# A change to a kernel

A Trainium2 kernel in Tile. Each change is traced through the code before it is run; then its result is given, and at the end why.

## The inputs

The reference program's inputs, by name, type and shape:

~~~text
x: float32 [6250, 256]
src: int32 [200000]
dst: int32 [200000]
edge_attr_3: float32 [200000, 3]
L0_gnn_W: float32 [256, 256]
L0_gnn_a_src: float32 [8, 32]
L0_gnn_a_dst: float32 [8, 32]
L0_gnn_edge_W: float32 [256, 3]
L0_gnn_edge_b: float32 [256]
L0_gnn_bias: float32 [256]
L0_mix_Wq: float32 [256, 256]
L0_mix_bq: float32 [256]
L0_mix_Wk: float32 [256, 256]
L0_mix_bk: float32 [256]
L0_mix_Wv: float32 [256, 256]
L0_mix_bv: float32 [256]
L0_mix_Wo: float32 [256, 256]
L0_mix_bo: float32 [256]
L0_mix_W1: float32 [256, 1024]
L0_mix_b1: float32 [1024]
L0_mix_W2: float32 [1024, 256]
L0_mix_b2: float32 [256]
L0_mix_ln1_g: float32 [256]
L0_mix_ln1_b: float32 [256]
L0_mix_ln2_g: float32 [256]
L0_mix_ln2_b: float32 [256]
L0_ffn_W1: float32 [256, 1024]
L0_ffn_b1: float32 [1024]
L0_ffn_Wg: float32 [1024, 8]
L0_ffn_bg: float32 [8]
L0_ffn_Wd: float32 [8, 1024, 256]
L0_ffn_bd: float32 [8, 256]
~~~

## The kernel

This version passes the check below. Parts that the changes do not touch are left out, as marked.

~~~python
import numpy as np
import concourse.bass as bass
import concourse.tile as tile
from concourse import mybir
from concourse.bass import ds
F32 = mybir.dt.float32
FR = mybir.dt.float32r
F16 = mybir.dt.float16
BF = mybir.dt.bfloat16
I32 = mybir.dt.int32
AF = mybir.ActivationFunctionType
ALU = mybir.AluOpType
AX = mybir.AxisListType
ET = mybir.EngineType
N = 6250
D = 256
NT = 49
NP = NT * 128
E = 200000
NG = 98
NGP = 104
NCP = NGP * 16
ROWC = 13
NSUB = 2 * NG
TROW = 264
TPAD = 6400
SENT = N
BIG = 1.0e30
WG = tuple(int(np.ceil(11.1 * (g + 1) / NG)) + 2 for g in range(NG))
WMAX = max(WG)
WIN = 113
AOFF = WIN - 1
ADUM = 6400
AROWS = ADUM + 256
COMB = ((74, 98), (50, 74), (23, 50), (10, 23), (0, 10))
NB = len(COMB)
PAIRS = tuple(((0,) if p == 24 else (47 - 2 * p, 48 - 2 * p)) for p in range(25))
MB = ((0, 10), (10, 18), (18, 23), (23, 24), (24, 25))
MBG = tuple(g0 for g0, _ in COMB)
MROW = tuple(128 * PAIRS[p1 - 1][0] for _, p1 in MB)
ROUND = ((0, 10), (10, 20), (20, 25))
RT = tuple(sum(len(PAIRS[p]) for p in range(*r)) for r in ROUND)
REG = tuple(128 * (t + 1) for t in RT)
NSLOT = tuple(t + 7 for t in RT)
XROW = 1282
HID = 1024
NEXP = 8
def rows_of(v):
    return np.ascontiguousarray(np.repeat(v.reshape((4, 4) + v.shape[1:]).swapaxes(0, 1).reshape(v.shape), 8, axis=0))
# ... lines 50 to 83 left out
COFF, CONSTS = host_consts()
# ... lines 85 to 172 left out
class Plan:
    LAT = dict(T=500, S=400, V=300, P=200, D=0)
    switch = 1300
    def __init__(self, kinds):
        self.free, self.jobs, self.events = {}, [], {}
        self.kinds = kinds
        self.slots = {n: 0 for names in kinds.values() for n in names}
        self.n, self.new, self.used, self.log = 0, [], {}, None
        self.table = "e"
        self.got = {k: names[0] for k, names in kinds.items()}
    def spawn(self, job, rank, at=0):
        self.n += 1
        self.jobs.append(dict(job=job, rank=(rank, self.n), base=at, top=at, want=None, dead=False))
# ... lines 186 to 276 left out
class K:
    def __init__(self, ctx, nc, tc, A, out):
        self.ctx, self.nc, self.tc, self.A, self.out = ctx, nc, tc, A, out
        ec = ctx.enter_context
        self.cst = ec(tc.tile_pool(name="cst", bufs=1))
        self.ps = ec(tc.tile_pool(name="ps", bufs=1, space=bass.MemoryType.PSUM))
        self.dr = ec(tc.tile_pool(name="dr", bufs=1, space=bass.MemoryType.DRAM))
        self.plan = Plan(dict(zh=["zh0", "zh1"], aT=["aT0", "aT1"], nu=["nu"], sm=["s0", "s1", "s2"], d=["s1", "s2"], tl=["tl0", "tl1", "tl2"]))
    def c(self, name):
        lo, hi = COFF[name]
        return self.cs[:, lo:hi]
    def bank(self, name):
        return self.ps.tile([128, 512], F32, name=self.plan.got[name], bufs=1)
    def split(self, src, hi, lo, n):
        yield "S", 90 + n
        self.nc.scalar.activation(hi, src, AF.Copy)
        yield "V", 70 + 1.05 * n
        self.nc.vector.tensor_tensor(lo, src, hi.bitcast(F32) if hi.dtype == FR else hi, op=ALU.subtract)
    def rstd(self, wk, out, var, n, name):
        nc = self.nc
        v = wk.tile([128, n], F32, name=name + "_v")
        y = wk.tile([128, n], F32, name=name + "_y")
        t = wk.tile([128, n], F32, name=name + "_t")
# ... lines 300 to 303 left out
        yield "S", 130
        nc.scalar.activation(y, y, AF.Exp, scale=-0.5)
        yield "V", 80
        nc.vector.tensor_tensor(t, y, y, op=ALU.mult)
# ... lines 308 to 311 left out
    def first(self, wk):
        nc, A, cst, dr = self.nc, self.A, self.cst, self.dr
        V, S = nc.vector, nc.scalar
        S.preload_act_table_set("natural_log_exp_and_others")
        self.cs = cst.tile([128, CONSTS.shape[1]], F32, name="cs")
        self.ones = cst.tile([128, 128], F32, name="ones")
        V.memset(self.ones, 1.0)
        self.rs = cst.tile([128, NT], F32, name="rs")
        self.nmr = cst.tile([128, NT], F32, name="nmr")
        self.tab = dr.tile([TPAD, TROW], F32, name="tab")
        self.xt = dr.tile([NT, 128, 512], F32, name="xt")
        self.acc = dr.tile([AROWS, 264], F32, name="acc")
        self.fp = dr.tile([NSUB, 264], F32, name="fp")
        self.at = dr.tile([NGP, 36, 512], F32, name="at")
        self.grec = dr.tile([128, NGP, 56], I32, name="grec")
        self.reld = dr.tile([NCP * 128], F16, name="reld")
        self.mrow = dr.tile([NCP, 386], BF, name="mrow")
        self.mrefd = dr.tile([128, NG + 1, 2], F32, name="mrefd")
        self.base = dr.tile([NP, D], F32, name="base")
        self.iow = cst.tile([128, WMAX, 2], F16, name="iow")
        self.rel2 = cst.tile([128, NSUB], F32, name="rel2")
        self.mref = cst.tile([128, NG + 1, 2], F32, name="mref")
        self.flag = cst.tile([1, 1], I32, name="flag")
        self.est = cst.tile([128, 4, D], FR, name="estk")
        self.ad = cst.tile([128, 2], F32, name="ad")
        self.invs = cst.tile([128, 1], F32, name="invs")
        self.on2 = cst.tile([96, 256], FR, name="on2")
        self.wdd = dr.tile([NEXP, 128, 4096], F16, name="wdd")
        self.reg = [dr.tile([NEXP * REG[r] + 128, XROW], F32, name=f"reg{r}") for r in range(len(ROUND))]
        self.jk = cst.tile([128, 256], F32, name="junk")
        self.sw, self.sh, self.yi = (cst.tile([128, 1], F32, name=k) for k in ("sw", "shd", "yi"))
    def p_weights(self, wk):
        nc, A = self.nc, self.A
        V, S, PE = nc.vector, nc.scalar, nc.tensor
        W = wk.tile([128, 2, D], F32, name="Wn", bufs=1)
        WT = wk.tile([128, 2, D], F32, name="WTn", bufs=1)
        acol = wk.tile([128, 2, 2], F32, name="acol", bufs=1)
# ... lines 349 to 353 left out
        sq = wk.tile([128, 512], F32, name="sq", bufs=1)
        ss = wk.tile([128, 2], F32, name="ss", bufs=1)
        Wf = W.rearrange("p a b -> p (a b)")
        yield "V", 600
        V.scalar_tensor_tensor(sq, Wf, 1.0, Wf, op0=ALU.mult, op1=ALU.mult, accum_out=ss[:, 0:1])
        yield "V", 80
        sq2 = wk.tile([128, 2], F32, name="sq2", bufs=1)
        V.scalar_tensor_tensor(sq2, acol[:, 0, :], 1.0, acol[:, 0, :], op0=ALU.mult, op1=ALU.mult, accum_out=ss[:, 1:2])
        ab = wk.tile([128, 2, 8], F32, name="ab", bufs=1)
# ... lines 363 to 366 left out
        t = wk.tile([128, 4], F32, name="p2t", bufs=1)
        b = wk.tile([128, 1], I32, name="p2b", bufs=1)
        sc = wk.tile([128, 1], F32, name="sc", bufs=1)
# ... lines 370 to 376 left out
        S.activation(t[:, 3:4], t[:, 2:3], AF.Ln)
        S.activation(t[:, 3:4], t[:, 3:4], AF.Exp, scale=0.5)
        for j in range(2):
            yield "V", 80
            V.tensor_scalar(ab[:, j, :], self.c("hm")[:, 8 * j:8 * j + 8], acol[:, 0, j:j + 1], None, op0=ALU.mult)
        yield "V", 300
        V.tensor_single_scalar(b, t[:, 3:4].bitcast(I32), 0x7F800000, op=ALU.bitwise_and)
        V.tensor_scalar(self.invs, b.bitcast(F32), 2.0 ** -14, None, op0=ALU.mult)
        V.reciprocal(sc, self.invs)
        we = wk.tile([128, 2, 264], F32, name="we", bufs=1)
        for m in range(2):
# ... lines 388 to 396 left out
        self.weh = wk.tile([128, 2, 264], FR, name="weh", bufs=1)
        self.wel = wk.tile([128, 2, 264], FR, name="wel", bufs=1)
        yield from self.split(we, self.weh, self.wel, 528)
        yield ("set", "we")
    def p_stats(self, wk):
        nc, V = self.nc, self.nc.vector
        for b in range(7):
            if b >= 3:
                yield ("ev", [("tab", t) for t in range(7 * b - 21, 7 * b - 14)])
            x = wk.tile([128, 7, D], F32, name="x7", bufs=3)
            yield "D", 600, "i"
            nc.sync.dma_start(x, self.A["x"][896 * b:896 * b + 896, :].rearrange("(k p) f -> p k f", p=128))
            yield ("set", ("x", b), 4000)
            self.plan.spawn(self.p_batch(wk, b, x), b)
    def p_batch(self, wk, b, x):
        V = self.nc.vector
        yield ("ev", ("x", b))
        st = wk.tile([128, 7, 2], F32, name="st", bufs=3)
        bs = wk.tile([128, 7, 6], F32, name="bs", bufs=3)
# ... lines 416 to 421 left out
        sl = slice(7 * b, 7 * b + 7)
# ... lines 423 to 427 left out
    def p_tile(self, wk, t, x):
        nc = self.nc
        V, S, PE = nc.vector, nc.scalar, nc.tensor
        yield ("get", "tl")
        xn = wk.tile([128, D], F32, name="xn", bufs=3)
        yield "S", 310
        S.activation(xn, x, AF.Identity, bias=self.nmr[:, t:t + 1], scale=self.rs[:, t:t + 1])
        yield ("get", "zh")
        pt = self.bank("zh")
# ... lines 437 to 439 left out
        xb = wk.tile([128, 2, 2, 128], FR, name="xb", bufs=3)
# ... lines 441 to 454 left out
        row = wk.tile([128, TROW], F32, name="row", bufs=3)
# ... lines 456 to 462 left out
    def p_encoder(self, wk):
        nc, A = self.nc, self.A
        V, S = nc.vector, nc.scalar
        est = wk.tile([128, D], F32, name="est", bufs=1)
        esa = wk.tile([128, D], F32, name="esa", bufs=1)
# ... lines 468 to 473 left out
        eh = wk.tile([128, D], FR, name="eh", bufs=1)
        el = wk.tile([128, D], F32, name="el", bufs=1)
        yield "V", 340
        V.tensor_tensor(est, est, esa, op=ALU.add)
# ... lines 478 to 485 left out
    def p_index(self, wk):
        nc, A = self.nc, self.A
        V, S, P = nc.vector, nc.scalar, nc.gpsimd
        dci = wk.tile([128, 6 * ROWC], I32, name="dci", bufs=1)
        cfs = wk.tile([128, NSUB], I32, name="cfs", bufs=1)
        sbr = wk.tile([128, NSUB], I32, name="sbr", bufs=1)
        pms = wk.tile([128, NSUB], F32, name="pms", bufs=1)
        wl = wk.tile([128, ROWC], F32, name="wl", bufs=1)
        nb, nm = NB - 1, len(MBG) - 1
        bi = wk.tile([1, 2 * nb + nm], I32, name="bi", bufs=1)
# ... lines 496 to 502 left out
        self.id16 = self.cst.tile([128, 128], F16, name="id16")
        yield "V", 100
        V.tensor_copy(self.id16, self.c("ident"))
        yield ("set", "ix", 4000)
        yield ("ev", "ix")
        yield "V", 900
        V.memset(self.mref, 0.0)
        V.tensor_copy(self.iow, self.c("iota")[:, 0:WMAX, None].to_broadcast([128, WMAX, 2]))
        V.tensor_tensor(self.rel2, sbr, cfs, op=ALU.subtract)
        V.tensor_tensor(self.rel2, self.rel2, pms, op=ALU.subtract)
        on2 = self.ones[0:96, 0:1].to_broadcast([96, 256])
        V.tensor_scalar(self.on2, on2, 1.0, None, op0=ALU.mult)
        z = wk.tile([128, 264], F32, name="z264", bufs=1)
# ... lines 516 to 519 left out
        dc = wk.tile([128, 6, ROWC], F32, name="dcf", bufs=1)
        tmp = wk.tile([128, 4, 2, ROWC], F32, name="tmpb", bufs=1)
# ... lines 522 to 532 left out
        bf = wk.tile([1, 2 * nb + nm], F32, name="bf", bufs=1)
# ... lines 534 to 540 left out
    def p_block(self, wk, t):
        nc, A = self.nc, self.A
        V, S, P = nc.vector, nc.scalar, nc.gpsimd
        bk = wk.tile([128, 528], I32, name="m_x", bufs=2)
        gr = wk.tile([128, 8, 56], I32, name="m_qp", bufs=2)
        ar = wk.tile([96, 512], F32, name="m_y", bufs=2)
# ... lines 547 to 558 left out
        rq = wk.tile([128, 128], F16, name="m_rq", bufs=1)
        mt = wk.tile([128, 386], BF, name="m_xn", bufs=1)
        yield "V", 200
        V.tensor_tensor(rq, di, dc(3), op=ALU.subtract)
# ... lines 563 to 567 left out
        eq = wk.tile([128, 2, 8, 16], F32, name="m_at", bufs=1)
# ... lines 569 to 572 left out
        V.tensor_tensor(eq, eq, self.c("side").rearrange("p (n c) -> p n c", n=2)[:, :, None, :].to_broadcast([128, 2, 8, 16]), op=ALU.mult)
        vm = gr[:, :, 32:48].bitcast(BF).rearrange("p g (n c) -> p n g c", n=2)
        yield "V", 200
        V.tensor_scalar(vm, eq, BIG, -BIG, op0=ALU.mult, op1=ALU.add)
# ... lines 577 to 590 left out
        ne = wk.tile([128, 128], F32, name="n_jk", bufs=1)
        yield "V", 200
        V.scalar_tensor_tensor(ne[:, 0:127], di[:, 1:128], 0.0, di[:, 0:127], op0=ALU.add, op1=ALU.is_lt, accum_out=self.bad[:, t:t + 1])
        hl = wk.tile([96, 2, 512], FR, name="m_xT", bufs=1)
# ... lines 595 to 601 left out
    def p_blocks(self, wk, ts):
# ... lines 603 to 606 left out
        if ts[-1] == 0:
            yield ("ev", [("pb", t) for t in range(ROWC)])
            V = self.nc.vector
# ... lines 610 to 619 left out
    def prologue(self, mx):
        self.dc = mx.tile([128, 6 * ROWC], I32, name="dc", bufs=1)
        self.bad = self.cst.tile([128, 20], F32, name="bad")
        with self.tc.tile_pool(name="su", bufs=2, side="right") as wk:
# ... lines 624 to 632 left out
    def edge_pools(self, wk, mx):
        self.wk = wk
        self.ld, self.gt, self.st, self.oh, self.gi = {}, {}, {}, {}, {}
        self.npair = 0
        self.at4 = [self.wk.tile([128, 512], FR, name=f"at4{k}", bufs=1) for k in range(2)]
        z = mx.tile([128, 264], F32, name="m_x1", bufs=1)
        self.nc.vector.memset(z, 0.0)
        self.nc.scalar.dma_start(self.acc.rearrange("(p a) f -> p a f", p=128), z[:, None, :].to_broadcast([128, AROWS // 128, 264]))
        for t in self.at4:
            self.nc.vector.tensor_scalar(t, self.ones[:, 0:1].to_broadcast([128, 512]), self.c("one2"), None, op0=ALU.mult)
    def e_loads(self):
        nc, wk = self.nc, self.wk
        t3 = self.tab.bitcast(F16).rearrange("n (s f) -> s n f", s=2)[:, :, 0:256]
        for i in range(NG):
# ... lines 647 to 653 left out
            rb = wk.tile([128, 2048], F16, name="rb", bufs=2)
            mk = wk.tile([128, 386], BF, name="mk", bufs=3)
            hw = wk.tile([128, 4, 256], F16, name="hw", bufs=2)
# ... lines 657 to 668 left out
    def e_index(self):
        for i in range(NG):
            g = NG - 1 - i
            yield ("ev", ("pb", g // 8))
            if i >= 6:
                yield ("ev", [("sx", i - 6), ("st", i - 6, 0), ("st", i - 6, 1)])
            gi = self.wk.tile([128, 56], I32, name="gi", bufs=6)
            yield "D", 600, "i"
            self.nc.sync.dma_start(gi, self.grec[:, g, :])
            self.gi[i] = gi
            yield ("set", ("gi", i), 2300)
    def e_gather(self):
        nc, wk = self.nc, self.wk
        for i in range(NG):
            yield ("ev", ("gi", i))
            for s in (1, 0):
# ... lines 685 to 687 left out
                G = wk.tile([128, 8, TROW], F32, name="G", bufs=6)
# ... lines 689 to 711 left out
    def e_done(self, i, n):
        yield ("ev", [("pr", k) for k in range(n - 7, n + 1)])
        yield ("set", ("sc", i))
    def e_pair(self, i, q, j, n):
        nc, wk = self.nc, self.wk
        V, S, PE = nc.vector, nc.scalar, nc.tensor
        at4, rb, mk, hw, _ = self.ld[i]
        if j == 0:
            oht = wk.tile([128, 512], F16, name="oht", bufs=2)
            self.oh[i, q] = oht
            yield "V", 263
            V.tensor_scalar(oht.rearrange("p (c e) -> p c e", c=4), rb.rearrange("p (c q e) -> p q c e", c=4, q=4)[:, q], self.c("p64"), None, op0=ALU.is_equal)
            yield ("set", ("oh", i, q))
        else:
            yield ("ev", ("oh", i, q))
            oht = self.oh.pop((i, q))
        at = self.st[i]
        hs = wk.tile([128, 512], F32, name="hs", bufs=2)
# ... lines 730 to 740 left out
        pr = wk.tile([128, 512], F32, name="pr", bufs=3)
# ... lines 742 to 749 left out
    def e_softmax(self, i, prs):
        nc, wk = self.nc, self.wk
        g = NG - 1 - i
        V, S, PE = nc.vector, nc.scalar, nc.tensor
        mk, gi = self.ld[i][2], self.ld[i][4]
        rc = gi[:, 16:32].bitcast(F16).rearrange("p (c z) -> p c z", z=2)
        vm = gi[:, 32:48].bitcast(BF)
        W = WG[g]
        if i >= 2:
            yield ("ev", [("ag", i - 2, 0), ("ag", i - 2, 1)])
        msk = wk.tile([128, 16, W, 2], F16, name="msk", bufs=2)
# ... lines 761 to 763 left out
        sp = wk.tile([128, 2, 4, 4, 8], F16, name="sp", bufs=1)
# ... lines 765 to 771 left out
        at = self.st.pop(i)
# ... lines 773 to 775 left out
        a1 = wk.tile([128, 128], F32, name="a1", bufs=1)
# ... lines 777 to 779 left out
        aT = wk.tile([128, 128], F32, name="a3")
        yield "V", 202
        V.scalar_tensor_tensor(aT, a1, 0.2, a1, op0=ALU.mult, op1=ALU.max)
        th = wk.tile([128, 2], F32, name="th")
        jk = wk.tile([128, 256], F32, name="jk", bufs=1)
# ... lines 785 to 787 left out
        tm = wk.tile([128, 2, 16], F32, name="tm")
# ... lines 789 to 794 left out
        cc = wk.tile([128, 2], F32, name="cc")
# ... lines 796 to 799 left out
        f = wk.tile([128, 128], F32, name="f")
        yield "V", 263
        V.tensor_tensor_scan(f, mk[:, 0:128], aT, cc[:, 0:1], op0=ALU.add, op1=ALU.max)
        m = wk.tile([128, 128], F32, name="m")
        yield "V", 263
        V.tensor_tensor_scan(m[:, 127::-1], mk[:, 128:0:-1], f[:, 127::-1], cc[:, 1:2], op0=ALU.add, op1=ALU.max)
        d = wk.tile([128, 128], F32, name="f")
        yield "V", 202
        V.tensor_tensor(d, aT, m, op=ALU.subtract)
        yield "S", 100, "i"
        S.activation(self.mref[:, g, :], m[:, 0:128:127], AF.Copy)
        ex = wk.tile([128, 128], F32, name="ex")
        yield "S", 293, "", "e"
        S.activation(ex, d, AF.Exp, scale=self.invs)
        yield ("get", "sm")
        xp = self.bank("sm")
        yield "T", 120
        PE.transpose(xp[:, 0:128], ex, self.c("ident"))
        eh = wk.tile([128, 128], F16, name="eh")
        el = wk.tile([128, 128], F16, name="el")
# ... lines 820 to 825 left out
        sh = wk.tile([128, 16, W, 8], F16, name="sh", bufs=1)
        sl = wk.tile([128, 16, W, 8], F16, name="sl", bufs=1)
# ... lines 828 to 835 left out
    def e_aggregate(self, i, s, msk, eh, el, sh, sl):
        nc, wk = self.nc, self.wk
        V, S, PE = nc.vector, nc.scalar, nc.tensor
# ... lines 839 to 841 left out
        G = self.gt[i, s].bitcast(F16)
        W = WG[g]
        KW = W * n
        ext = wk.tile([128, 2, 128], F32, name="ext")
        oh = wk.tile([128, 128], F32, name="oh")
        sq = wk.tile([128, 128], F32, name="sq", bufs=1)
        yield "S", 480, "i"
        S.activation(sq[:KW, :WIN], self.c("iota")[:KW, :WIN], AF.Square, bias=self.rel2[:KW, j:j + 1])
        S.activation(oh[:KW, :WIN], sq[:KW, :WIN], AF.Relu, bias=self.ones[:KW, 0:1], scale=-1.0)
        yield ("get", "sm")
        dn = self.bank("sm")
# ... lines 853 to 857 left out
        dS = wk.tile([8, 128], F32, name="dS")
# ... lines 859 to 861 left out
        for h in range(2):
            yield ("get", "nu")
            nu = self.ps.tile([128, 8, W, 4], F32, name="nu", bufs=1)
# ... lines 865 to 880 left out
        rw = wk.tile([128, 264], F32, name="rw")
# ... lines 882 to 886 left out
        yield "T", 455
        PE.matmul(pw[0:WIN, 0:264], oh[:KW, 0:WIN], rw[:KW], start=True, stop=True)
        ws = wk.tile([128, 264], F32, name="ws")
        yield "S", 275
# ... lines 891 to 900 left out
    def edges(self):
        pl = self.plan
        pl.spawn(self.e_index(), 0)
        pl.spawn(self.e_loads(), 0)
        pl.spawn(self.e_gather(), 0)
        pl.spawn(self.e_scores(), 0)
    def c_batch(self, wk, b):
        nc, A = self.nc, self.A
        V, S, PE, P = nc.vector, nc.scalar, nc.tensor, nc.gpsimd
# ... lines 910 to 915 left out
        ei = wk.tile([64, 4], I32, name="c_ei", bufs=1)
        er = wk.tile([64, 64], I32, name="c_er", bufs=1)
        TR = wk.tile([64, 264], F32, name="c_T", bufs=1)
        FR_ = wk.tile([64, 264], F32, name="c_F", bufs=1)
        rt = wk.tile([64, 2, 8], F32, name="c_rt", bufs=1)
# ... lines 921 to 932 left out
        ef = wk.tile([64, 4], F32, name="c_ef", bufs=1)
        u = wk.tile([64, 8], F32, name="c_u", bufs=1)
        ix = wk.tile([64, 2], I32, name="c_ix", bufs=1)
# ... lines 936 to 948 left out
        V.tensor_scalar(u[:nb, 5:6], u[:nb, 5:6], self.c("pcol")[:nb], None, op0=ALU.add)
        V.tensor_copy(ix[:nb], u[:nb, 4:6])
        yield "P", 1040
        P.indirect_dma_start(out=FR_[:nb], out_offset=None, in_=self.acc, in_offset=bass.IndirectOffsetOnAxis(ap=ix[:nb, 0:1], axis=0))
        yield ("set", ("cf", b), 2500)
        c8 = wk.tile([64, 8], F32, name="c_c8", bufs=1)
        dg = wk.tile([64, 8, 64], F32, name="c_dg", bufs=1)
        EQ = wk.tile([64, 64], F32, name="c_EQ", bufs=1)
        ea = wk.tile([64, 64], F32, name="c_ea", bufs=1)
# ... lines 958 to 968 left out
        M = wk.tile([64, 8], F32, name="c_M", bufs=1)
# ... lines 970 to 977 left out
        yield "S", 130, "", "e"
        S.activation(rt[:nb], rt[:nb], AF.Exp, scale=self.invs[:nb])
        yield "V", 80
        V.tensor_scalar(rt[:nb, 1, :], rt[:nb, 1, :], u[:nb, 0:1], None, op0=ALU.mult)
# ... lines 982 to 996 left out
        yield "P", 1040
        P.indirect_dma_start(out=self.acc, out_offset=bass.IndirectOffsetOnAxis(ap=ix[:nb, 1:2], axis=0), in_=ro[:nb], in_offset=None)
        yield ("set", ("cb", b), 2500)
    def m_weight(self, wk, src, hi, lo, n):
        stg = wk.tile([128, 2048], F32, name="big", bufs=1)
        yield "D", 600
        self.nc.sync.dma_start(stg[:, 0:n], src)
        yield ("set", ("mw", id(hi)), 3000)
        yield ("ev", ("mw", id(hi)))
        st = stg[:, 0:n]
        yield "S", 90 + 0.9 * n
        self.nc.scalar.activation(hi, st, AF.Copy)
        yield "V", 70 + 1.05 * n
        self.nc.vector.tensor_tensor(lo, st, hi.bitcast(F32), op=ALU.subtract)
    def m_prep(self, wk):
        nc, A, V, S, PE, P = self.nc, self.A, self.nc.vector, self.nc.scalar, self.nc.tensor, self.nc.gpsimd
        yield ("ev", "blocks")
        self.wb = wk.tile([128, 2, 2048], FR, name="m_wb", bufs=1)
# ... lines 1015 to 1018 left out
        br = wk.tile([128, 2048], F32, name="big", bufs=1)[0:96, 0:512]
        self.brow = wk.tile([96, 512], FR, name="m_brow", bufs=1)
# ... lines 1021 to 1029 left out
        V.tensor_tensor(br, br, self.brow.bitcast(F32), op=ALU.subtract)
        V.tensor_scalar(br, br, self.c("r1")[0:96], None, op0=ALU.mult)
        V.scalar_tensor_tensor(self.brow, self.brow.bitcast(F32), self.c("r0")[0:96], br, op0=ALU.mult, op1=ALU.add)
        self.kvacc = wk.tile([128, 2, 129], F32, name="m_x1", bufs=1)
        vt = wk.tile([128, 2, 2, 129], F32, name="m_y2", bufs=1)
# ... lines 1035 to 1045 left out
        self.kvm = wk.tile([128, 2, 132], F32, name="m_kvm", bufs=1)
# ... lines 1047 to 1051 left out
        wqo = wk.tile([128, 2, 2, 2, 256], FR, name="m_wqo", bufs=1)
# ... lines 1053 to 1058 left out
        self.w2 = wk.tile([128, 8, 256], F32, name="m_w2", bufs=1)
        self.b1 = wk.tile([128, 8], F32, name="m_b1", bufs=1)
        self.lnr = wk.tile([128, 4, 256], F32, name="m_lnr", bufs=1)
        lnc = wk.tile([128, 4], F32, name="m_lnc", bufs=1)
        stg = wk.tile([128, 2048], F32, name="big", bufs=1)
# ... lines 1064 to 1074 left out
        for j in range(2):
            sj = stg[:, 1024 * j:1024 * j + 1024]
            yield "S", 1100
            S.activation(self.w1[0][:, j], sj, AF.Copy, scale=lnc[:, j:j + 1])
            yield "V", 1200
            V.scalar_tensor_tensor(self.w1[1][:, j], sj, lnc[:, j:j + 1], self.w1[0][:, j].bitcast(F32), op0=ALU.mult, op1=ALU.subtract)
# ... lines 1081 to 1097 left out
    def m_a(self, wk, t):
        nc = self.nc
        V, S, PE = nc.vector, nc.scalar, nc.tensor
        xa = wk.tile([128, 2, 2, 128], FR, name="m_xb", bufs=2)
# ... lines 1102 to 1114 left out
        r = wk.tile([128, 256], F32, name="m_r", bufs=2)
        yield "S", 275
        S.activation(r, d[:, 0:256], AF.Relu, scale=-1.0)
        yield "S", 310, "", "e"
        S.activation(r, r, AF.Exp, scale=-1.0)
        kp = wk.tile([128, 256], F32, name="m_qp", bufs=2)
        yield "V", 335
# ... lines 1122 to 1128 left out
        K = min(128, N - 128 * t)
# ... lines 1130 to 1137 left out
    def norm(self, wk, y, sm, nt, bits=False):
        V, S = self.nc.vector, self.nc.scalar
        jk = self.jk
        q = wk.tile([128, 6, 2], F32, name="n_q", bufs=4)
# ... lines 1142 to 1149 left out
        if bits:
            i = lambda k: a(k).bitcast(I32)
            yield "V", 70
            V.tensor_single_scalar(i(2), i(1), 1, op=ALU.arith_shift_right)
            yield "V", 70
            V.tensor_scalar(i(2), i(2), -1.0, float(0x5F3759DF), op0=ALU.mult, op1=ALU.add)
        else:
            yield "S", 400, "", "e"
            S.activation(a(2), a(1), AF.Ln)
            S.activation(a(2), a(2), AF.Exp, scale=-0.5)
        for o in (2, 2, 4) if bits else (4,):
            yield "V", 70
# ... lines 1162 to 1167 left out
        V.tensor_tensor(a(5), a(4), a(0), op=ALU.mult)
        return q
    def m_loads(self, wk):
        for p in range(25):
# ... lines 1172 to 1174 left out
            xb = wk.tile([128, 2, 512], FR, name="m_xb", bufs=2)
# ... lines 1176 to 1179 left out
            x = wk.tile([128, 2, 256], F32, name="m_x", bufs=2)
# ... lines 1181 to 1184 left out
    def m_b(self, wk, p):
        nc = self.nc
        V, S, PE, P = nc.vector, nc.scalar, nc.tensor, nc.gpsimd
        nt, t0 = len(PAIRS[p]), PAIRS[p][0]
# ... lines 1189 to 1193 left out
        qp = wk.tile([128, 2, 256], F32, name="m_qp", bufs=2)
        for m in range(2):
# ... lines 1196 to 1204 left out
            r = wk.tile([128, 256], F32, name="m_r", bufs=2)
            yield "S", 275
            S.activation(r[:, 0:n], d[:, 0:n], AF.Relu, scale=-1.0)
            yield "S", 310, "", "e"
            S.activation(r[:, 0:n], r[:, 0:n], AF.Exp, scale=-1.0)
            yield "V", 335
            V.scalar_tensor_tensor(qp[:, m, 0:n], d[:, 0:n], 0.0, r[:, 0:n], op0=ALU.max, op1=ALU.add)
            yield ("put", "d")
        y = wk.tile([128, 2, 256], F32, name="m_y", bufs=2)
        sm = wk.tile([128, 2], F32, name="m_sm", bufs=4)
        for t in range(nt):
# ... lines 1216 to 1220 left out
            z = wk.tile([128, 2, 4], F32, name="m_z", bufs=2)
# ... lines 1222 to 1224 left out
            yield "V", 80
            V.reciprocal(z, z)
            at = wk.tile([128, 256], F32, name="m_at", bufs=1)
            yield "V", 340
# ... lines 1229 to 1235 left out
            aT = wk.tile([128, 2, 2, 128], FR, name="m_aT", bufs=1)
# ... lines 1237 to 1252 left out
        for t in range(nt):
            yield "S", 310
            S.activation(y[:, t], y[:, t], AF.Identity, bias=q[:, 5, t:t + 1], scale=q[:, 4, t:t + 1])
        if p >= 1:
            yield ("ev", ("w1", p - 1))
# ... lines 1258 to 1263 left out
        xT = wk.tile([128, 2, 2, 256], FR, name="m_xT", bufs=1)
# ... lines 1265 to 1269 left out
        x1 = wk.tile([128, 2, 256], F32, name="m_x1", bufs=1)
        yield "V", 70 + 265 * nt
        V.tensor_tensor(x1[:, 0:nt], y[:, 0:nt], g2(0), op=ALU.mult)
        hid = wk.tile([128, 8, 256], F32, name="big", bufs=1)
        def first(m):
            d = self.bank("d")
            yield "T", 670, "i"
            k = 0
            for j in range(2):
                for s, w in three:
                    PE.matmul(d[:, 0:n], self.w1[w][:, j, 128 * m:128 * m + 128], xT[:, s, j, 0:n], start=(k == 0), stop=(k == 5))
                    k += 1
            yield ("mark", m)
            return d
# ... lines 1284 to 1297 left out
        y = wk.tile([128, 2, 256], F32, name="m_y2", bufs=1)
        sm = wk.tile([128, 2], F32, name="m_sm", bufs=4)
        for t in range(nt):
# ... lines 1301 to 1306 left out
            yield "V", 340
            V.scalar_tensor_tensor(y[:, t], d[:, 0:256], 1.0, x1[:, t], op0=ALU.mult, op1=ALU.add, accum_out=sm[:, t:t + 1])
            yield ("put", "d")
        yield ("set", ("w2", p))
# ... lines 1311 to 1313 left out
        for t in range(nt):
            yield "S", 310
            S.activation(y[:, t], y[:, t], AF.Identity, bias=q[:, 5, t:t + 1], scale=q[:, 4, t:t + 1])
        yield "V", 70 + 265 * nt
        V.tensor_tensor(y[:, 0:nt], y[:, 0:nt], g2(1), op=ALU.mult)
# ... lines 1319 to 1323 left out
    def pow2(self, wk, s, sq, name):
        nc, V, S = self.nc, self.nc.vector, self.nc.scalar
        inv = wk.tile([128, 1], F32, name=name + "_i", bufs=1)
        t = wk.tile([128, 1], F32, name=name + "_t", bufs=1)
        b = wk.tile([128, 1], I32, name=name + "_b", bufs=1)
# ... lines 1329 to 1331 left out
        S.activation(t, t, AF.Ln)
        S.activation(t, t, AF.Exp, scale=0.5)
        yield "V", 300
        V.tensor_single_scalar(b, t.bitcast(I32), 0x7F800000, op=ALU.bitwise_and)
        V.tensor_scalar(inv, b.bitcast(F32), 2.0 ** -13, None, op0=ALU.mult)
        V.reciprocal(s, inv)
        return inv
    def x_weights(self, wk):
        nc, A = self.nc, self.A
        V, S, PE = nc.vector, nc.scalar, nc.tensor
        sq = wk.tile([128, 26], F32, name="x_sq", bufs=1)
        b = wk.tile([128, 16], F32, name="x_b", bufs=1)
        yield "D", 600
        nc.sync.dma_start(b[:, 0:8], A["fb1"])
        for e in range(9):
            stg = wk.tile([128, 2048], F32, name="m_w2", bufs=1)
            jk = wk.tile([128, 2048], F32, name="m_wqo", bufs=1)
# ... lines 1349 to 1352 left out
            for j in range(2):
                yield "S", 1050, "i"
                S.activation(jk[:, 0:1024], stg[:, 1024 * j:1024 * j + 1024], AF.Square, accum_out=sq[:, 2 * e + j:2 * e + j + 1], scale=1.0 if e < 8 else 32.0)
        yield "V", 100
        V.scalar_tensor_tensor(b[:, 8:16], b[:, 0:8], 2.0, b[:, 0:8], op0=ALU.mult, op1=ALU.mult, accum_out=sq[:, 18:19])
# ... lines 1358 to 1361 left out
        t = wk.tile([128, 2], F32, name="x_t", bufs=1)
# ... lines 1363 to 1369 left out
        V.tensor_tensor(self.yi, wi, hi, op=ALU.mult)
        for e in range(8):
            stg = wk.tile([128, 2048], F32, name="m_w2", bufs=1)
            h = wk.tile([128, 2, 2048], F16, name="m_wqo", bufs=1)
# ... lines 1374 to 1377 left out
            for j in range(2):
                sl = slice(1024 * j, 1024 * j + 1024)
                yield "S", 1050, "i"
                S.activation(h[:, 0, sl], stg[:, sl], AF.Copy, scale=self.sw)
                yield "V", 1200
                V.scalar_tensor_tensor(h[:, 1, sl], stg[:, sl], self.sw, h[:, 0, sl], op0=ALU.mult, op1=ALU.subtract)
            yield "D", 600
            nc.sync.dma_start(self.wdd[e], h.rearrange("p s f -> p (s f)"))
        zr = wk.tile([128, 2048], F32, name="m_w2", bufs=1)
        yield "V", 1400
        V.memset(zr[:, 0:XROW], 0.0)
        V.memset(zr[:, 1280:1281], 1.0e9)
        yield "D", 600
        for r in range(len(ROUND)):
            nc.sync.dma_start(self.reg[r][NEXP * REG[r]:NEXP * REG[r] + 128], zr[:, 0:XROW])
        yield ("set", "wd", 3000)
    def x_prep(self, close):
        nc, A = self.nc, self.A
        V, S, PE = nc.vector, nc.scalar, nc.tensor
# ... lines 1397 to 1399 left out
        pool = self.tc.tile_pool(name="xm", bufs=1, side="right")
        wk = pool.__enter__()
        fw = wk.tile([128, 2, 2048], FR, name="x_fw")
        stg = wk.tile([128, 2048], F32, name="x_H", bufs=2)
        self.fb1 = wk.tile([128, 8], F32, name="x_b1")
        self.fwg = wk.tile([128, 8, 32], F32, name="x_wg")
        self.fbg = wk.tile([128, 8], F32, name="x_bg")
        self.tok = wk.tile([128, NT], F32, name="x_tok")
# ... lines 1408 to 1412 left out
        nc.sync.dma_start(self.tok, A["tokid"])
        yield ("set", "xl", 3000)
        yield ("ev", "xl")
        for j in range(2):
            sj = slice(1024 * j, 1024 * j + 1024)
            yield "S", 1050, "i"
            S.activation(fw[:, 0, sj], stg[:, sj], AF.Copy)
            yield "V", 1150
            V.tensor_tensor(fw[:, 1, sj], stg[:, sj], fw[:, 0, sj].bitcast(F32), op=ALU.subtract)
        self.fw1 = [fw[:, s].rearrange("p (j f) -> p j f", j=2) for s in range(2)]
        self.triB = wk.tile([128, 128], BF, name="x_tri")
        self.onB = wk.tile([128, 128], BF, name="x_on")
        self.run = wk.tile([128, len(ROUND), 8], F32, name="x_run")
        yield "V", 360
        V.tensor_copy(self.triB, self.c("tri"))
        V.tensor_copy(self.onB, self.ones)
        V.memset(self.run, 0.0)
        yield ("set", "xp")
        for b, (p0, p1) in enumerate(MB):
            yield ("ev", ("cb", b))
            for p in range(p0, p1):
                yield ("ev", ("b", p))
                if p >= 3:
                    yield ("ev", ("x1", p - 3))
                yield ("spawn", self.x_first(wk, p), 2000 + p)
        yield ("ev", "xdone")
        pool.__exit__(None, None, None)
    def x_rounds(self, close):
        nc = self.nc
        yield ("ev", ["mixed", "wd"])
        close()
        pool = self.tc.tile_pool(name="xs", bufs=1)
        wk = pool.__enter__()
        self.wd = wk.tile([128, 8, 2, 8, 256], F16, name="s_wd")
        for e in range(8):
            yield "D", 600
            nc.sync.dma_start(self.wd[:, e].rearrange("p s m c -> p (s m c)"), self.wdd[e])
        yield ("set", "xw", 4000)
        yield ("ev", ["xp", "xw"])
        for r in range(len(ROUND)):
            yield from self.x_slots(wk, r)
        yield ("ev", [("xs", n) for n in range(sum(NSLOT))])
        yield ("set", "xdone")
        pool.__exit__(None, None, None)
    def x_first(self, wk, p):
        nc = self.nc
        V, S, PE, P = nc.vector, nc.scalar, nc.tensor, nc.gpsimd
        nt, t0 = len(PAIRS[p]), PAIRS[p][0]
        n = 128 * nt
        rd = next(r for r in range(len(ROUND)) if p < ROUND[r][1])
        run = self.run[:, rd]
        ac = wk.tile([128, 2, 264], F32, name="x_ac", bufs=3)
        bs = wk.tile([128, 2, 256], F32, name="x_bs", bufs=3)
        yield "D", 1200
        r0 = AOFF + 128 * t0
        nc.sync.dma_start(ac[:, 0:nt], self.acc[r0:r0 + n].rearrange("(t p) f -> p t f", p=128))
        nc.sync.dma_start(bs[:, 0:nt], self.base[128 * t0:128 * t0 + n].rearrange("(t p) f -> p t f", p=128))
        yield ("set", ("xa", p), 2500)
        yield ("ev", ("xa", p))
        r = wk.tile([128, 2, 8], F32, name="x_r", bufs=2)
        yield "V", 80
        V.tensor_scalar(r[:, 0:nt], ac[:, 0:nt, 256:264], 1e-10, None, op0=ALU.max)
        yield "V", 80
        V.reciprocal(r[:, 0:nt], r[:, 0:nt])
        yield "V", 80
        V.tensor_scalar(r[:, 0:nt], r[:, 0:nt], self.invs, None, op0=ALU.mult)
        yield "V", 70 + 265 * nt
        x2 = ac[:, :, 0:256]
        V.tensor_tensor(x2[:, 0:nt].rearrange("p t (h e) -> p t h e", h=8), x2[:, 0:nt].rearrange("p t (h e) -> p t h e", h=8), r[:, 0:nt, :, None].to_broadcast([128, nt, 8, 32]), op=ALU.mult)
        sm = wk.tile([128, 2], F32, name="x_sm", bufs=4)
        for t in range(nt):
            yield "V", 340
            V.scalar_tensor_tensor(x2[:, t], x2[:, t], 1.0, bs[:, t], op0=ALU.mult, op1=ALU.add, accum_out=sm[:, t:t + 1])
        nq = yield from self.norm(wk, x2, sm, nt, True)
        xn = bs
        for t in range(nt):
            yield "S", 310
            S.activation(xn[:, t], x2[:, t], AF.Identity, bias=nq[:, 5, t:t + 1], scale=nq[:, 4, t:t + 1])
        if p >= 2:
            yield ("ev", ("xT", p - 2))
        yield ("get", "d")
        d = self.bank("d")
        yield "T", 450
# ... lines 1496 to 1498 left out
        xT = wk.tile([128, 2, 2, 256], FR, name="x_xT", bufs=2)
        yield from self.split(d[:, 0:2 * n].rearrange("p (j c) -> p j c", j=2), xT[:, 0, :, 0:n], xT[:, 1, :, 0:n], 2 * n)
        yield ("put", "d")
        if p >= 2:
            yield ("ev", ("xh", p - 2))
        Hh = wk.tile([128, 2, 8, 128], F16, name="x_Hh", bufs=2)
        Hl = wk.tile([128, 2, 8, 128], F16, name="x_Hl", bufs=2)
        Hf = wk.tile([128, 2048], F32, name="x_H", bufs=2).rearrange("p (m c) -> p m c", m=8)
        def first(m):
            d = self.bank("d")
            yield "T", 670, "i"
            k = 0
            for j in range(2):
                for s, w in ((0, 0), (0, 1), (1, 0)):
                    PE.matmul(d[:, 0:n], self.fw1[w][:, j, 128 * m:128 * m + 128], xT[:, s, j, 0:n], start=(k == 0), stop=(k == 5))
                    k += 1
            yield ("mark", m)
            return d
        ahead = None
        for m in range(8):
            if ahead is None:
                yield ("get", "d")
                ahead = yield from first(m)
            d, ahead = ahead, None
            if m < 7 and (yield ("try", "d")):
                ahead = yield from first(m + 1)
            yield "S", 310, m, "g"
            S.activation(Hf[:, m, 0:n], d[:, 0:n], AF.Gelu, bias=self.fb1[:, m:m + 1])
            yield ("put", "d")
            if m % 4 == 3:
                u = m // 4
                hv = Hf[:, 4 * u:4 * u + 4, 0:n].rearrange("p m (t c) -> p t m c", t=nt)
                for t in range(nt):
                    yield "S", 90 + 460, "i"
                    S.activation(Hh[:, t, 4 * u:4 * u + 4], hv[:, t], AF.Copy, scale=self.sh)
                    yield "V", 610
                    V.scalar_tensor_tensor(Hl[:, t, 4 * u:4 * u + 4], hv[:, t], self.sh, Hh[:, t, 4 * u:4 * u + 4], op0=ALU.mult, op1=ALU.subtract)
        yield ("set", ("xT", p))
        if p >= 2:
            yield ("ev", ("x1", p - 2))
        yield ("get", "d")
        lg = self.bank("d")
        yield "T", 900
        for u in range(2):
            for v in range(4):
                PE.matmul(lg[32 * v:32 * v + 32, 0:n], self.fwg[:, 4 * u + v, :], Hf[:, 4 * u + v, 0:n], start=(u == 0), stop=(u == 1), tile_position=(0, 32 * v))
        XR = [wk.tile([128, XROW + 6], F32, name=f"x_XR{t}", bufs=2) for t in range(nt)]
        for t in range(nt):
            yield "S", 310, "i"
            S.activation(XR[t][:, 1024:1280], x2[:, t], AF.Copy)
            for s, H in ((0, Hh), (1, Hl)):
                yield "D", 600, "i"
                nc.sync.dma_start(XR[t][:, 512 * s:512 * s + 512].bitcast(F16).rearrange("p (m c) -> p m c", m=8), H[:, t].rearrange("p m c -> p (m c)"), transpose=True)
        yield ("set", ("xh", p))
        ls = wk.tile([128, 256], F32, name="x_ls", bufs=2)
        yield "S", 275
        S.activation(ls[:, 0:n], lg[:, 0:n], AF.Copy)
        yield ("put", "d")
        yield ("get", "d")
        d = self.bank("d")
        yield "T", 860
        for t in range(nt):
            PE.matmul(d[:, 8 * t:8 * t + 8], ls[:, 128 * t:128 * t + 128], self.c("sel8"), start=True, stop=True)
        q = wk.tile([128, 6, 2, 8], F32, name="x_q", bufs=2)
        w = wk.tile([128, 6, 2], F32, name="x_wt", bufs=2)
        b8 = lambda a: a[:, :, None].to_broadcast([128, nt, 8])
        sl = slice(0, nt)
        yield "V", 90
        V.tensor_tensor(q[:, 0, sl], d[:, 0:8 * nt].rearrange("p (t e) -> p t e", e=8), self.fbg[:, None, :].to_broadcast([128, nt, 8]), op=ALU.add)
        yield ("put", "d")
        yield "V", 90
        V.tensor_reduce(w[:, 0, sl], q[:, 0, sl], axis=AX.X, op=ALU.max)
        yield "V", 90
        V.tensor_tensor(q[:, 1, sl], q[:, 0, sl], b8(w[:, 0, sl]), op=ALU.subtract)
        yield "S", 130, "", "e"
        S.activation(q[:, 2, sl], q[:, 1, sl], AF.Exp)
        yield "V", 90, "i"
        V.tensor_scalar(q[:, 3, sl], q[:, 1, sl], 0.0, -8.0, op0=ALU.is_equal, op1=ALU.mult)
        yield "V", 90
        V.tensor_tensor(q[:, 3, sl], q[:, 3, sl], self.c("e8")[:, None, :].to_broadcast([128, nt, 8]), op=ALU.add)
        yield "V", 90
        V.tensor_reduce(w[:, 1, sl], q[:, 3, sl], axis=AX.X, op=ALU.min)
        yield "V", 90
        V.tensor_reduce(w[:, 2, sl], q[:, 2, sl], axis=AX.X, op=ALU.add)
        yield "V", 90
        V.tensor_scalar(w[:, 1, sl], w[:, 1, sl], 8.0, None, op0=ALU.add)
        yield "V", 90
        V.reciprocal(w[:, 5, sl], w[:, 2, sl])
        oh = wk.tile([128, 2, 8], BF, name="x_oh", bufs=2)
        yield "V", 90
        V.tensor_tensor(q[:, 4, sl], self.c("e8")[:, None, :].to_broadcast([128, nt, 8]), b8(w[:, 1, sl]), op=ALU.is_equal)
        last = 128 * (t0 + nt) > N
        if last:
            yield "V", 90
            V.tensor_scalar(w[:, 3, nt - 1:nt], self.tok[:, NT - 1:NT], float(N), None, op0=ALU.is_lt)
            yield "V", 90
            V.tensor_scalar(q[:, 4, nt - 1], q[:, 4, nt - 1], w[:, 3, nt - 1:nt], None, op0=ALU.mult)
        yield "V", 90
        V.tensor_copy(oh[:, sl], q[:, 4, sl])
        if p:
            yield ("ev", ("xr", p - 1))
        yield ("get", "d")
        d = self.bank("d")
        yield "T", 60
        of = oh[:, sl].rearrange("p t e -> p (t e)")
        PE.matmul(d[:, 0:8 * nt], self.triB, of, start=True, stop=True)
        PE.matmul(d[:, 16:16 + 8 * nt], self.onB, of, start=True, stop=True)
        dv = d[:, 0:32].rearrange("p (k t e) -> p k t e", k=2, t=2)
        for t in range(nt):
            yield "V", 90
            V.tensor_tensor(q[:, 5, t], dv[:, 0, t], run, op=ALU.add)
            yield "V", 90
            V.tensor_tensor(run, run, dv[:, 1, t], op=ALU.add)
        yield ("put", "d")
        yield ("set", ("xr", p))
        yield "V", 90
        V.tensor_tensor(q[:, 5, sl], q[:, 5, sl], q[:, 4, sl], op=ALU.mult)
        yield "V", 90
        V.tensor_reduce(w[:, 4, sl], q[:, 5, sl], axis=AX.X, op=ALU.add)
        yield "V", 90
        V.scalar_tensor_tensor(w[:, 4, sl], w[:, 1, sl], float(REG[rd]), w[:, 4, sl], op0=ALU.mult, op1=ALU.add)
        if last:
            yield "V", 90
            V.tensor_scalar(w[:, 3, nt - 1:nt], w[:, 3, nt - 1:nt], -1.0e6, 1.0e6, op0=ALU.mult, op1=ALU.add)
            yield "V", 90
            V.tensor_tensor(w[:, 4, nt - 1:nt], w[:, 4, nt - 1:nt], w[:, 3, nt - 1:nt], op=ALU.add)
        ix = wk.tile([128, 2], I32, name="x_ix", bufs=2)
        yield "V", 90
        V.tensor_copy(ix[:, sl], w[:, 4, sl])
        yield "V", 90
        V.tensor_copy(w[:, 3, sl], self.tok[:, t0:t0 + nt])
        for t in range(nt):
            yield "V", 70
            V.tensor_copy(XR[t][:, 1280:1282], w[:, 3::2, t])
        yield ("set", ("xi", p), 3000)
        yield ("ev", ("xi", p))
        for t in range(nt):
            yield "P", 1040
            P.indirect_dma_start(out=self.reg[rd], out_offset=bass.IndirectOffsetOnAxis(ap=ix[:, t:t + 1], axis=0), in_=XR[t][:, 0:XROW], in_offset=None,
                                 bounds_check=NEXP * REG[rd] - 1, oob_is_err=False)
        yield ("set", ("x1", p), 2500)
    def x_slots(self, wk, r):
        nc, A = self.nc, self.A
        V, S, PE = nc.vector, nc.scalar, nc.tensor
        f = wk.tile([128, 4, 8], F32, name="s_f")
        fi = wk.tile([128, 8], I32, name="s_fi")
        g = wk.tile([128, 2, 8], F32, name="s_g")
        h = wk.tile([128, 4], F32, name="s_h")
        pad = wk.tile([1, 8], I32, name="s_pad", bufs=2)
        st = wk.tile([1, 2, 128], I32, name="s_st", bufs=2)
        io = self.c("pcol")
        e8 = self.c("e8")
        run, reg, R = self.run[:, r], self.reg[r], REG[r]
        yield ("ev", [("x1", p) for p in range(*ROUND[r])])
        yield "V", 1700
        V.scalar_tensor_tensor(f[:, 0], e8, float(R), run, op0=ALU.mult, op1=ALU.add)
# ... lines 1655 to 1657 left out
        V.tensor_single_scalar(fi, fi, 7, op=ALU.arith_shift_right)
# ... lines 1659 to 1689 left out
    def x_slot(self, wk, r, k, n, st):
        nc, A = self.nc, self.A
        V, S, PE, P = nc.vector, nc.scalar, nc.tensor, nc.gpsimd
        reg, R = self.reg[r], REG[r]
        HT = wk.tile([128, 2, 8, 128], F16, name="s_HT", bufs=3)
        xr = wk.tile([128, 258], F32, name="s_xr", bufs=3)
        bd = wk.tile([128, 256], F32, name="s_bd", bufs=3)
# ... lines 1697 to 1717 left out
        ti = wk.tile([128, 1], I32, name="s_ti", bufs=3)
# ... lines 1719 to 1726 left out
    def comb_chain(self, wk):
        for b in range(NB):
            yield from self.c_batch(wk, b)
    def general(self, wk):
        nc, A, tc = self.nc, self.A, self.tc
        V, S, PE, P, sy = nc.vector, nc.scalar, nc.tensor, nc.gpsimd, nc.sync
        st = self.dr.tile([AROWS, 272], F32, name="gst")
        z = wk.tile([128, 272], F32, name="g_z", bufs=1)
# ... lines 1735 to 1737 left out
        wB = wk.tile([128, 5, 256], F32, name="g_w", bufs=1)
# ... lines 1739 to 1742 left out
        with tc.For_i(0, NCP, 1) as i:
            sr = wk.tile([128, 1], I32, name="g_sr", bufs=1)
            dc = wk.tile([128, 1], I32, name="g_dc", bufs=1)
            db = wk.tile([128, 128], I32, name="g_db", bufs=1)
            ea = wk.tile([128, 3], F32, name="g_ea", bufs=1)
# ... lines 1748 to 1751 left out
            gs = wk.tile([128, TROW], F32, name="g_gs", bufs=1)
            gd = wk.tile([128, TROW], F32, name="g_gd", bufs=1)
            so = wk.tile([128, 272], F32, name="g_so", bufs=1)
# ... lines 1755 to 1757 left out
            hs = wk.tile([128, 264], F32, name="g_hs", bufs=1)
            hd = wk.tile([128, 264], F32, name="g_hd", bufs=1)
# ... lines 1760 to 1762 left out
            en = wk.tile([128, 256], F32, name="g_en", bufs=1)
# ... lines 1764 to 1768 left out
            al = wk.tile([128, 8], F32, name="g_al", bufs=1)
# ... lines 1770 to 1772 left out
            EQ = wk.tile([128, 128], F32, name="g_EQ", bufs=1)
            eb = wk.tile([128, 128], F32, name="g_eb", bufs=1)
            df = wk.tile([128, 1], F32, name="g_df", bufs=1)
# ... lines 1776 to 1779 left out
            dg = wk.tile([128, 8, 128], F32, name="g_dg", bufs=1)
            V.tensor_tensor(dg, self.c("ident")[:, None, :].to_broadcast([128, 8, 128]), al[:, :, None].to_broadcast([128, 8, 128]), op=ALU.mult)
            M = wk.tile([128, 8], F32, name="g_M", bufs=1)
            tm = wk.tile([128, 4, 128], F32, name="g_tm", bufs=1)
# ... lines 1784 to 1789 left out
            rp = wk.tile([128, 2], F32, name="g_rp", bufs=1)
# ... lines 1791 to 1794 left out
            wi = wk.tile([128, 1], I32, name="g_wi", bufs=1)
            V.tensor_copy(wi, rp[:, 0:1])
            sn = wk.tile([128, 272], F32, name="g_sn", bufs=1)
            V.tensor_tensor(sn[:, 264:272], so[:, 264:272], M, op=ALU.max)
            ex = wk.tile([128, 2, 8], F32, name="g_ex", bufs=1)
            V.tensor_tensor(ex[:, 0], so[:, 264:272], sn[:, 264:272], op=ALU.subtract)
            V.tensor_tensor(ex[:, 1], al, sn[:, 264:272], op=ALU.subtract)
            S.activation(ex, ex, AF.Exp, scale=self.invs)
            b = lambda t, k: t[:, k, :, None].to_broadcast([128, 8, 32])
            h3 = lambda t: t[:, 0:256].rearrange("p (h e) -> p h e", h=8)
# ... lines 1805 to 1813 left out
    def fallback(self):
        nc, tc = self.nc, self.tc
        rv = nc.values_load(self.flag[0:1, 0:1], min_val=0, max_val=1 << 24, skip_runtime_bounds_check_because="a count of misplaced edges")
        with tc.If(rv > 0):
            with tc.tile_pool(name="gk", bufs=1) as wk:
# ... lines 1819 to 1826 left out
def body(nc, tc, A, out):
    from contextlib import ExitStack
    with ExitStack() as ctx:
        o = K(ctx, nc, tc, A, out)
        ctx.enter_context(tc.manual_schedule())
        with tc.tile_pool(name="cm", bufs=1) as cm:
            mix = tc.tile_pool(name="mx", bufs=1)
            mx = mix.__enter__()
            o.prologue(mx)
            edge = tc.tile_pool(name="wk", bufs=2, side="right")
# ... lines 1837 to 1846 left out
def kernel(**inputs):
    import concourse.bacc as bacc
    from concourse.bass_utils import run_bass_kernel_spmd
    nc = bacc.Bacc("TRN2", target_bir_lowering=False, num_devices=1)
    arrays = {"in_" + k: v for k, v in host_layout(inputs).items()}
    A = {k[3:]: nc.dram_tensor(k, v.shape, mybir.dt.from_np(v.dtype), kind="ExternalInput").ap() for k, v in arrays.items()}
    out = nc.dram_tensor("out", (N, D), F32, kind="ExternalOutput").ap()
    with tile.TileContext(nc) as tc:
        body(nc, tc, A, out)
    r = run_bass_kernel_spmd(nc, [arrays], core_ids=[0])
    return r.results[0]["out"]
~~~

## The check

Each version is built for the chip and then run in the instruction-level simulator with its race detector on. The run must end, and the outputs must be finite and agree with the reference within bounds. A version can fail by a data race, a semaphore race, a deadlock, NaN or inf, wrong values, a read of memory that it has not written, or a refusal by the build. The simulator fills memory that was never written with NaN and refuses most reads of bytes that still belong to an earlier tile. Tile gives a tile its slot at its first write; tiles of one tag take their slots in the order in which the code first writes them, while other ready work may be reordered; a deadlock over slots is found when the kernel is built. The race detector takes semaphore waits and drains, with what follows from them, as order. Queue order serves between TensorE's matmuls and transposes, except in the row-tile case below; on another engine it does not order a compute instruction's write after an earlier compute instruction's read, whatever the distance. It also counts as data races, when nothing orders them, two engines on one PSUM bank and 32-partition quadrant, reads included; two matmuls from different row tiles of one tiling mode into one bank and quadrant; and two Pool instructions in which different Q7 cores both read or both write the same 16 partitions, the cores being counted from each operand's start partition. A wait on an engine's compute instruction covers its earlier compute instructions. Most reads of SBUF or PSUM bytes last written under another tensor's name are refused, padding included.

## Change 1, to the kernel above

~~~diff
--- before.py
+++ after.py
@@ -1433,7 +1433,7 @@
             for p in range(p0, p1):
                 yield ("ev", ("b", p))
                 if p >= 3:
-                    yield ("ev", ("x1", p - 3))
+                    yield ("ev", ("xh", p - 3))
                 yield ("spawn", self.x_first(wk, p), 2000 + p)
         yield ("ev", "xdone")
         pool.__exit__(None, None, None)
@@ -1534,15 +1534,15 @@
                     yield "V", 610
                     V.scalar_tensor_tensor(Hl[:, t, 4 * u:4 * u + 4], hv[:, t], self.sh, Hh[:, t, 4 * u:4 * u + 4], op0=ALU.mult, op1=ALU.subtract)
         yield ("set", ("xT", p))
-        if p >= 2:
-            yield ("ev", ("x1", p - 2))
+        if p >= 3:
+            yield ("ev", ("x1", p - 3))
         yield ("get", "d")
         lg = self.bank("d")
         yield "T", 900
         for u in range(2):
             for v in range(4):
                 PE.matmul(lg[32 * v:32 * v + 32, 0:n], self.fwg[:, 4 * u + v, :], Hf[:, 4 * u + v, 0:n], start=(u == 0), stop=(u == 1), tile_position=(0, 32 * v))
-        XR = [wk.tile([128, XROW + 6], F32, name=f"x_XR{t}", bufs=2) for t in range(nt)]
+        XR = [wk.tile([128, XROW + 6], F32, name=f"x_XR{t}", bufs=3) for t in range(nt)]
         for t in range(nt):
             yield "S", 310, "i"
             S.activation(XR[t][:, 1024:1280], x2[:, t], AF.Copy)
~~~

### Trace

1. Diff, hunk by hunk.
 - `x_prep`: the spawn of `x_first(p)` for p >= 3 now waits for `("xh", p - 3)` instead of `("x1", p - 3)`.
 - `x_first`, the wait before `lg`: `p >= 2` with `("x1", p - 2)` becomes `p >= 3` with `("x1", p - 3)`.
 - Tags `x_XR0` and `x_XR1` go from 2 to 3 buffers. No bank, shape or index changes.

2. Space. One XR row is 1288 × 4 = 5152 bytes, so the two tags grow by 10304 bytes per partition, to 30912. The printed tiles of pool `xm` then come to roughly 106 KB. Of the pools beside it (`cst`, `cm`, what is left of `mx`, later `xs`), `cst` has an unprinted `CONSTS` width, so no total can be formed. No overflow is shown.

3. Events. `("xh", p)` is set after the two transposes, and `("x1", p)` after the scatter. `x_first(0)` to `x_first(2)` have neither wait; p = 3 needs `xh` 0 and then `x1` 0; p = 24 needs `xh` 21 and `x1` 21. Every wait points to a lower p, so the events alone form no cycle.

4. Do the three XR slots suffice? XR(p) is first written after `("x1", p - 3)`, whose scatter is the last reader of XR(p-3). At p = 3, XR(0) is finished; at p = 24 only `x_XR0` is taken. That closes XR.

5. Tags used before `lg`. `x_ac` and `x_bs` have 3 buffers. The last use of `ac` is the `XR[t][:, 1024:1280]` copy, before `xh`, and `xn = bs` is used earlier, so `("xh", p - 3)` covers both. `x_sm` and `n_q` have 4. `x_xT` is guarded by `("xT", p - 2)`. `x_Hh`, `x_Hl` and `x_H` are guarded by `("xh", p - 2)`, set after `lg` and the transposes. `x_r` (2) has its last use in the early scaling multiply, before `xT` of that pair, but its next first write comes before the `xT` wait; its order rests on rank and loads.

6. Tags used after `lg`: `x_ls`, `x_q`, `x_wt`, `x_oh`, `x_ix`, all `bufs=2`. The removed wait `("x1", p - 2)` stood before all of them and put every access of pair p-2 ahead of pair p's first write. What replaces it?
 - `("xr", p - 1)` comes after `q[:, 0, sl]` and `w[:, 0, sl]` are written, so it is too late for `x_q` and `x_wt`. It also fires before the later reads of `w` and `ix`.
 - `("xh", p - 2)` fires before p-2 has written `ls`.
 - `("x1", p - 3)` covers pair p-3 only.
 Three pairs may thus be in this part with two slots.

7. p = 2 by hand. It has no `x1` wait. Pairs 0 and 1 take both slots of `x_q` and `x_wt`. After `xh` 0, pair 2 runs its eight `first(m)` at 670 each, about 6 to 8 us with the Gelu and splits, plus what pair 1 still needs on the same engines. It then issues `lg`, `ls` and the `sel8` product and writes `q`.
 Pair 0 after `xh` 0 has `ls`, that product, and about two dozen dependent Vector steps of 90 plus `LAT` V = 300, four more because `last` holds for tile 48. That is about 12 to 14 us. Its `AF.Exp` wants table `"e"` while pairs 1 and 2 want `"g"`, with `switch = 1300`, so it can be put off.
 The two times are near each other. Pair 2's `q[:, 0]` can be emitted while pair 0 still has reads of `q` or `w` ahead.

8. What follows then? Pair 2's write needs the slot of pair 0; its release depends on all pair 0's accessors. Those are Vector instructions later in the same emitted order. The write waits for readers behind it: a cycle over slots, found at the build. It would not become a race, since the slot is not handed over early.

9. Middle and last trips. At p = 12, pair 10 must be past its `w[:, 3::2, t]` copies when pair 12 writes `w`. Vector and Scalar work of about 7 us per pair spaces `xh` 10 and `xh` 12 by some 14 us, so a regular flow may pass. At p = 24 the single tile shortens the spacing. The selection in `Plan` is left out, so the emitted order cannot be fixed.

10. Weighing. XR, `x_H`, `x_Hh` and `x_ac` hold. The faults left are the slot cycle over `x_q`/`x_wt`, possible and most exposed at p = 2, and space, which cannot be summed. A steady schedule could keep pairs p and p-2 apart, but no printed event does. The forecast leans to a slot deadlock, with considerable room for a pass.

Verdict before the run: it deadlocks (chance of passing: 42 in 100).

### Result

The version deadlocked.

~~~text
DeadlockException: Deadlock detected!
Tile x_q_49914 (needed by I-49921, InstTensorTensor from kernel.py::1567) is waiting for a slot of tag 'x_q' (without tag= or offset=, a tile's tag is its name) of pool 'xm' (bufs=2); all of that tag's slots are held by x_q_49751, x_q_49814.
If the tiles on a line above must be live at the same time, raise bufs= for their tag or give some of them another tag.
  line 1854, in kernel: with tile.TileContext(nc) as tc:
~~~

## Trying a fix

Steps 6 and 8 found it: I-49921 writes `q[:, 0, sl]` of a third pair while `x_q_49751` and `x_q_49814` hold both slots. Since `("x1", p - 3)` allows three pairs, `x_ls`, `x_q`, `x_wt`, `x_oh`, `x_ix` need three slots, as does step 5's unguarded `x_r`.

~~~diff
--- before.py
+++ after.py
@@ -1470,5 +1470,5 @@
         yield ("set", ("xa", p), 2500)
         yield ("ev", ("xa", p))
-        r = wk.tile([128, 2, 8], F32, name="x_r", bufs=2)
+        r = wk.tile([128, 2, 8], F32, name="x_r", bufs=3)
         yield "V", 80
         V.tensor_scalar(r[:, 0:nt], ac[:, 0:nt, 256:264], 1e-10, None, op0=ALU.max)
@@ -1551,5 +1551,5 @@
                 nc.sync.dma_start(XR[t][:, 512 * s:512 * s + 512].bitcast(F16).rearrange("p (m c) -> p m c", m=8), H[:, t].rearrange("p m c -> p (m c)"), transpose=True)
         yield ("set", ("xh", p))
-        ls = wk.tile([128, 256], F32, name="x_ls", bufs=2)
+        ls = wk.tile([128, 256], F32, name="x_ls", bufs=3)
         yield "S", 275
         S.activation(ls[:, 0:n], lg[:, 0:n], AF.Copy)
@@ -1560,6 +1560,6 @@
         for t in range(nt):
             PE.matmul(d[:, 8 * t:8 * t + 8], ls[:, 128 * t:128 * t + 128], self.c("sel8"), start=True, stop=True)
-        q = wk.tile([128, 6, 2, 8], F32, name="x_q", bufs=2)
-        w = wk.tile([128, 6, 2], F32, name="x_wt", bufs=2)
+        q = wk.tile([128, 6, 2, 8], F32, name="x_q", bufs=3)
+        w = wk.tile([128, 6, 2], F32, name="x_wt", bufs=3)
         b8 = lambda a: a[:, :, None].to_broadcast([128, nt, 8])
         sl = slice(0, nt)
@@ -1585,5 +1585,5 @@
         yield "V", 90
         V.reciprocal(w[:, 5, sl], w[:, 2, sl])
-        oh = wk.tile([128, 2, 8], BF, name="x_oh", bufs=2)
+        oh = wk.tile([128, 2, 8], BF, name="x_oh", bufs=3)
         yield "V", 90
         V.tensor_tensor(q[:, 4, sl], self.c("e8")[:, None, :].to_broadcast([128, nt, 8]), b8(w[:, 1, sl]), op=ALU.is_equal)
@@ -1623,5 +1623,5 @@
             yield "V", 90
             V.tensor_tensor(w[:, 4, nt - 1:nt], w[:, 4, nt - 1:nt], w[:, 3, nt - 1:nt], op=ALU.add)
-        ix = wk.tile([128, 2], I32, name="x_ix", bufs=2)
+        ix = wk.tile([128, 2], I32, name="x_ix", bufs=3)
         yield "V", 90
         V.tensor_copy(ix[:, sl], w[:, 4, sl])
~~~

With three slots, pair p reuses those of pair p-3, whose scatter is emitted before `("x1", p - 3)` lets p reach `lg`; `x_r` of p-3 is finished before `("xh", p - 3)`. The six tags add 1560 bytes per partition before padding, on top of the 10304 of the change. The left-out `CONSTS` width hides the total, so space is the chief risk, above all beside pool `xs`. No wait or bank order changes, so a pass is likely. Chance of passing: 83 in 100.

The patched version passed the check.

The run confirms that the patch cures the fault for the check: the build completes, and the three `x_XR` buffers and the later `("x1", p - 3)` wait stay. The program was not run on a chip. Nothing of the change is given up but 1560 more bytes per partition before padding. The message names `x_q` alone, so the run does not prove that `x_r`, `x_ls`, `x_wt`, `x_oh` and `x_ix` each needed a third slot.

## Why change 1 failed

The message gives the first half of the rule: a tile cannot be placed while all slots of its tag are held by tiles still in use; the other half is that under `tc.manual_schedule()` a wait that only a later instruction on the same engine could end is a deadlock. Before the change, `("x1", p - 2)` stood ahead of `lg`. That event is set after the scatter, so every use of pair p-2's `q` had been issued before pair p wrote its own.

On a chip. The build stops while the instructions are being ordered, so no program exists and nothing reaches a chip.

The trace in hindsight. Step 6 decided it, with the cycle of step 8. One clause of step 8 is too narrow: the accessors of `q` are not all Vector instructions, since the `AF.Exp` on `q` runs on Scalar. The conclusion of the step stands.

Recounted: 1288 × 4 = 5152 bytes, growth 10304, XR total 30912. Pair 0 has 22 Vector operations from the first write of `q` to the XR copies, plus the four under `last`, so 26.

Steps 7 and 9 rest on cost estimates and on left-out selection lines. That pair 2 is the blocked one is not shown. The result settles the doubt between a slot cycle and a pass. The build stopped at `x_q`, so it leaves the order of `x_r` in step 5 open, and the patched version, which raises `x_r` together with the other tags, does not settle it either. The space doubt of step 2 is settled by the patched version, which keeps the three `x_XR` buffers, enlarges six further tags of the pool and still builds.

To carry over. When a wait between pipelined jobs is moved from p-2 to p-3, list every tag first written after that wait and check that its `bufs` covers three live jobs, or that another wait still puts the last uses of job p-2 ahead of the first write of job p. Do this for all of these tags, not only for the tag the change enlarges.
